# A change to a kernel

A Trainium2 kernel in raw Bass. Each change is traced through the code before it is run; then its result is given, and at the end why.

## The inputs

From the reference program:

~~~python
kernel_name = 'mk_adaln_d1_jaxref_r4_555c22'
~~~

The reference program's inputs, by name, type and shape:

~~~text
L0_attn_x: float32 [4, 512, 512]
L0_attn_Wq: float32 [512, 2048]
L0_attn_bq: float32 [2048]
L0_attn_Wk: float32 [512, 2048]
L0_attn_bk: float32 [2048]
L0_attn_Wv: float32 [512, 2048]
L0_attn_bv: float32 [2048]
L0_attn_Wo: float32 [2048, 512]
L0_attn_bo: float32 [512]
L0_ffn_gate_weight: float32 [8, 512]
L0_ffn_w_gate: float32 [8, 352, 512]
L0_ffn_w_up: float32 [8, 352, 512]
L0_ffn_w_down: float32 [8, 512, 352]
L0_ffn_sw_gate: float32 [704, 512]
L0_ffn_sw_up: float32 [704, 512]
L0_ffn_sw_down: float32 [512, 704]
L0_c: float32 [4, 512]
L0_wmod: float32 [512, 3072]
~~~

## The kernel

This version passes the check below. Parts that the changes do not touch are left out, as marked.

~~~python
from contextlib import ExitStack
import numpy as np
import concourse.bass as bass
from concourse import mybir
F32 = mybir.dt.float32
F32R = mybir.dt.float32r
I32 = mybir.dt.int32
U32 = mybir.dt.uint32
ALU = mybir.AluOpType
ACT = mybir.ActivationFunctionType
AX_X = mybir.AxisListType.X
P = 128
D = 512
DC = D // P
# ... lines 15 to 24 left out
E = 8
F = 352
FC = 3
FK = [P, P, F - 2 * P]
NX = E + 2
WG, WU, WD = 0, DC * F, 2 * DC * F
WE = 2 * DC * F + FC * D
NCH = 4 * NIT
CH = NX * WE // NCH
NSLOT = 2 * NT + E - 1
NB1 = 6
NB2 = NT - NB1
R0 = NT + NB1
Z0 = R0 + NSLOT
NJ = Z0 + NB2
# ... lines 40 to 43 left out
W0 = WE + DC * E
W1 = 2 * W0
C_SEED = 7
def h2_stored(b):
    return 16 * (2 + 2 * b)
# ... lines 49 to 54 stand in the diff
def out_banks(m):
    return [4, 5, 6, 7] if isinstance(m, int) and m == NIT - 1 else [1, 0, 1, 0]
ROUTES = [slice(0, NT - TT), slice(NT - TT, NT)]
ROW_AT = [r * (r + 1) // 2 * P for r in range(TT)]
# ... lines 59 to 71 left out
K_NO = {v: k for k, v in enumerate([v for v, (i, _) in enumerate(HALVES) if UNITS[i][0] == "k"])}
NK = len(K_NO)
Q_NO = {what: k for k, what in enumerate(
# ... lines 75 to 83 left out
assert MOD_DONE in K_NO and MOD_DONE > max(MOD_AFTER) + 2
# ... lines 85 to 95 left out
def chunks_of(p, b, first):
    if first:
        return 0, 2
    if isinstance(p, int) and p == HP - 1 and b:
        return 0, 0
    return (-2, 2, 7, 12)[b], (4, 5, 5, 4)[b]
def stage1_order(plain, half):
    plain(0)
    plain(1)
    half(0)
    plain(2)
    plain(3)
    for v in range(1, NV):
        half(v)
COEFS = [("iota", NT * E), ("keep", E * NT), ("edges", E * NT), ("one_e", E), ("tiles", NSLOT * E),
         ("lane", P), ("slot_tile", NOH), ("token", NT)]
COEF_AT = {name: sum(w for _, w in COEFS[:i]) for i, (name, _) in enumerate(COEFS)}
COEF_W = sum(w for _, w in COEFS)
def coefficients():
    e, t, j = np.arange(E), np.arange(NT), np.arange(NSLOT)
# ... lines 116 to 125 left out
    flat = np.concatenate([np.asarray(rows[name], np.float32) for name, _ in COEFS])
# ... lines 127 to 129 left out
def adaln_layer(nc, x, wq, bq, wk, bk, wv, bv, wo, bo, gate_t, wexp, c_t, wmod, ident_in, causal_in,
                tri_in, coef_in, out):
    ctx = ExitStack()
    with ctx:
# ... lines 134 to 143 left out
        wx_hi_d = dram("experts_hi", (P, NX * WE))
        wx_lo_d = dram("experts_lo", (P, NX * WE))
        rows_d = dram("ffn_rows", (N, D))
        y_d = dram("slot_results", (NSLOT * P, D))
        bank = [ctx.enter_context(nc.psum_tensor(f"bank{i}", [P, T], F32)) for i in range(8)]
# ... lines 149 to 181 left out
        mod_early = sbuf(s1m, "mod_early", [P, 2, DC, D])
# ... lines 183 to 263 left out
        xt_hi = sbuf(s3, "xt_hi", [P, 2, DC, P], F32R)
        xt_lo = sbuf(s3, "xt_lo", [P, 2, DC, P], F32R)
# ... lines 266 to 276 left out
        w_hi = sbuf(s3, "w", [P, W1 + W0 + WE], F32R)
        w_lo = w_hi[:, W0:]
        ht_hi = sbuf(s3, "ht_hi", [P, FC, P], F32R)
        ht_lo = sbuf(s3, "ht_lo", [P, FC, P], F32R)
# ... lines 281 to 296 left out
        ids = sbuf(s3, "slot_tokens", [P, NSLOT], U32)
        j_le = sbuf(s3, "j_le", [P, NSLOT, E])
        j_f = sbuf(s3, "j_f", [P, 6, NSLOT + 1])
        j_u = sbuf(s3, "j_u", [P, 3, NSLOT], U32)
        tab = sbuf(s3, "tab", [P, 6, NSLOT], I32)
        s3.close()
        g_hi, g_lo = (w[:, 0:WUA].rearrange("p (c n) -> p c n", c=DC)[:, :, F:WGA] for w in (w_hi, w_lo))
# ... lines 304 to 308 left out
        modw_ld = {0: sem("modw_ld0"), 3: sem("modw_ld_later"), 2: sem("modw_ld2")}
        modw_ld[4] = modw_ld[5] = modw_ld[3]
# ... lines 311 to 410 left out
        ht_ok = sem("ht_ok")
        y_full = sem("y_full")
        y_gb = sem("y_gb")
        y_add = sem("y_add")
        y_ev = sem("y_ev")
# ... lines 416 to 427 left out
        ids_ok = sem("slot_tokens_ok")
        g_ld = [sem(f"g_ld{i}") for i in range(TT)]
        f_w1 = sem("f_w1")
        tile_eq_ok = sem("tile_eq_ok")
# ... lines 432 to 437 stand in the diff
            for s, v in waits:
                eng.wait_ge(s, v)
        def turned_bank(b, i):
            return (2 + i, 4 + i, 4 + i % 2, (4, 5, 6, 3)[i])[b]
# ... lines 442 to 458 left out
        wmod_v = wmod.rearrange("(c p) n -> p c n", p=P)
# ... lines 460 to 475 left out
        def _(sp):
            sp.dma_start(c_in[:, :, :], c_t.rearrange("(c p) b -> p c b", p=P)).then_inc(c_ld, 16)
            def mod_weights(m, to):
                sp.dma_start(to, wmod_v[:, :, m * D:(m + 1) * D]).then_inc(modw_ld[m], 16)
# ... lines 480 to 483 left out
            mod_weights(0, stage[0])
            for t in range(TT):
                sp.dma_start(x_in[:, t, :], x_t[:, t, :]).then_inc(x0_ld[t], 16)
            for k in range(2):
                sp.dma_start(stage[1][:, 2 * k:2 * k + 2, :], wmod_v[:, 2 * k:2 * k + 2, D:2 * D]).then_inc(mod1_ld[k], 16)
            sp.dma_start(ident[:, :], ident_in).then_inc(const_ld, 16)
            sp.dma_start(causal[:, :], causal_in).then_inc(const_ld, 16)
            sp.dma_start(bq_c[:, :], bq).then_inc(const_ld, 16)
# ... lines 492 to 499 stand in the diff
            sp.dma_start(xs[2], x_t[:, 2 * TT:3 * TT, :]).then_inc(x_ld[1], 16)
            sp.dma_start(xs[3], x_t[:, 3 * TT:4 * TT, :]).then_inc(x_ld[2], 16)
            raw_weights(1)
            sp.wait_ge(mod_full, 4)
            mod_weights(5, w_x)
# ... lines 505 to 509 left out
            def store_h(k):
                sp.wait_ge(hlo_ok, 2 * TT * (k + 1))
                for which, part in enumerate((h_hi, h_lo)):
                    sp.dma_start(h_d[k, which], part[:, (2 * k + 1) * DC:(2 * k + 1) * DC + 2, :].bitcast(F32))                      .then_inc(h_st, 16)
            def load_h(k):
                for which, part in enumerate((h_hi, h_lo)):
# ... lines 516 to 524 left out
            def half(v):
                i, s = HALVES[v]
                kind, pair = UNITS[i]
                if v in RAW:
                    sp.wait_ge(ul_ok, 2 * (RAW[v] - 2) + 1)
                    sp.wait_ge(sum_ok, 4 * (RAW[v] - 1))
                    raw_weights(RAW[v])
                if v == 4:
                    sp.wait_ge(mod_ev, MOD_EV[5])
                    mod_weights(4, w_x)
                b0, b1 = 2 * s, 2 * s + 1
                if kind == "q":
                    for ready, b, h, slot in (((half_ok, sum_count(v, C22)), b1, 1, 3),
                                              ((half_ok, sum_count(v, C11)), b0, 0, 0),
                                              ((half_ok, sum_count(v, C12)), b1, 0, 1),
                                              ((half_ok, sum_count(v, C21)), b0, 1, 2)):
                        sp.wait_ge(*ready)
                        store_q(b, pair * 2 + h, slot)
                else:
                    kv = K_NO[v]
                    for k, (done, count, b, h) in enumerate(((k22_ok, kv + 1, b1, 1), (kl_ok, 3 * kv + 1, b0, 0),
                                                             (kl_ok, 3 * kv + 2, b1, 0), (kl_ok, 3 * kv + 3, b0, 1))):
                        e = ring_slot(4 * kv + k)
                        sp.wait_ge(done, count)
                        sp.dma_start(k_d[pair * B + b, :, :, h, :], ring[e].bitcast(F32)).then_inc(k_st[e], 16)
                        if v == NV - 1 and k == 0:
                            first_loads()
                if v in MOD_AFTER:
                    store_mod(MOD_AFTER[v])
                if v == 3:
                    sp.dma_start(bo_b[:, :], bo.to_broadcast([P, D])).then_inc(bo_ld, 16)
                if v == NV - 3:
                    sp.wait_ge(w_full, 7 * (NV - 2))
                    sp.dma_start(wv_raw[:, :, :], wv_v[:, :, 0:2 * P]).then_inc(wv_ld, 16)
                    for e in range(3):
                        sp.wait_ge(k_st[e], 16 * ring_uses(e, 16))
                    sp.dma_start(k_even[:, :, :, :].bitcast(F32).rearrange("p k h t -> p (k h t)"), k_v[:, 0, :])\
                      .then_inc(k_ld[0], 16)
                    for s in range(4):
                        sp.wait_ge(q_st[s], 16 * len(Q_NO))
                    load_q(0, 0)
                if v == NV - 2:
                    load_h(0)
                    sp.wait_ge(wv_ok, 1)
                    sp.wait_ge(q_ld, 16)
                    sp.dma_start(q_early[:, :, :], q_v[:, 1, :, 0:64]).then_inc(q_ld, 16)
# ... lines 571 to 582 left out
            stage1_order(plain, half)
# ... lines 584 to 595 left out
            def store_h2(b, lo=0, hi=TT):
                sp.wait_ge(h2_ok, b * TT + hi)
                sp.dma_start(rows_t[:, b * TT + lo:b * TT + hi, :], h2[:, lo:hi, :]).then_inc(h2_st, 16)
# ... lines 599 to 602 left out
            def load_shared(k, at, end):
                src = slice(E * WE + at, E * WE + end)
                for w, wx_d in ((w_hi, wx_hi_d), (w_lo, wx_lo_d)):
                    if k == 0:
                        sp.dma_start(w[:, 0:WUA].bitcast(F32).rearrange("p (c n) -> p c n", c=DC)[:, :, 0:F],
                                     wx_d[:, src].rearrange("p (c n) -> p c n", c=DC)).then_inc(we_ld[k], 16)
                    else:
                        to = slice(at + DC * E, end + DC * E)
                        sp.dma_start(w[:, to].bitcast(F32), wx_d[:, src]).then_inc(we_ld[k], 16)
            def step(p, b, first, last):
                n = p * B + b
                tail = b - 1 if isinstance(p, int) and p == HP - 1 else -1
# ... lines 615 to 637 left out
                if b == 1 and not (isinstance(p, int) and p == HP - 1):
                    nxt = (p + 1) * 2 * P
                    sp.wait_ge(wv_ok, p + 1)
                    sp.dma_start(wv_raw[:, :, :], wv_v[:, :, bass.ds(nxt, 2 * P)]).then_inc(wv_ld, 16)
# ... lines 642 to 659 left out
                if last:
# ... lines 661 to 665 left out
                    sp.wait_ge(v_full, NIT * 2)
                    for k in range(2):
                        sp.wait_ge(ch_st[k], 16 * NCH)
                    load_shared(0, WG, WU)
# ... lines 670 to 678 stand in the diff
            load_xr(3)
            def load_w(e, s):
                sp.dma_start(w_hi[:, s * W1:s * W1 + WE].bitcast(F32), wx_hi_d[:, e * WE:(e + 1) * WE]).then_inc(w_ld[s], 16)
                sp.dma_start(w_lo[:, s * W1:s * W1 + WE].bitcast(F32), wx_lo_d[:, e * WE:(e + 1) * WE]).then_inc(w_ld[s], 16)
# ... lines 683 to 710 left out
            sp.wait_ge(y_full, NT)
            load_w(0, 0)
            for m in range(NT + 4, R0):
                load_xin(m)
            sp.wait_ge(tab_ok, 1)
            def routed(r, k):
                n = r + R0
                nxt = sp.value_load(tab[0:1, 3, bass.ds(r, 1)], min_val=1, max_val=E + 1)
                load = [sp.value_load(tab[0:1, 4 + s, bass.ds(r, 1)], min_val=0, max_val=1) for s in range(2)]
                if not (isinstance(r, int) and r == 0):
                    store_y(r - 1, (k + 1) % 2)
                wait_apart(sp, (y_full, n))
                for s in range(2):
                    with sp.If(load[s]):
                        sp.dma_start(w_hi[:, s * W1:s * W1 + WE].bitcast(F32), wx_hi_d[:, bass.ds(nxt * WE, WE)])\
                          .then_inc(w_ld[s], 16)
                        sp.dma_start(w_lo[:, s * W1:s * W1 + WE].bitcast(F32), wx_lo_d[:, bass.ds(nxt * WE, WE)])\
                          .then_inc(w_ld[s], 16)
            def store_y(r, s):
                sp.wait_ge(y_ev, r + 1)
# ... lines 731 to 733 left out
            with sp.Fori(1, NSLOT // 2) as j:
                for k in range(2):
                    routed(j * 2 + k, k)
            routed(NSLOT - 1, 0)
            store_y(NSLOT - 1, 0)
            for i, t in enumerate(GATHER):
# ... lines 740 to 743 left out
        def _(pool):
# ... lines 745 to 749 left out
            def sums(i):
# ... lines 751 to 755 left out
                pool.tensor_tensor(s_raw[:, 2], w11, w21, ALU.subtract).then_inc(sum_ok, 1)
                pool.wait_ge(sum_ok, k + 1)
                pool.tensor_tensor(s_raw[:, 1], s_raw[:, 0], w11, ALU.subtract).then_inc(sum_ok, 1)
                pool.wait_ge(sum_ok, k + 3)
                pool.tensor_tensor(s_raw[:, 3], w12, s_raw[:, 1], ALU.subtract).then_inc(sum_ok, 1)
# ... lines 761 to 773 left out
            def run(what, base):
                for k, (raw, hi, lo, waits, done) in enumerate(what):
                    wait_apart(pool, *waits)
                    pool.tensor_copy(hi, raw).then_inc(split_hi, 1)
                    pool.wait_ge(split_hi, base + (k + 1))
                    pool.tensor_tensor(lo, raw, hi.bitcast(F32), ALU.subtract).then_inc(done, 1)
            def half(v):
                if v in SUMS:
                    sums(SUMS[v])
                if v in K_NO:
                    if v == NV - 1:
                        pool.wait_ge(w_full, 7 * NV)
                        run([(q_in[:, 0], q_nat_hi[:, 0], q_nat_lo[:, 0], [(q_ld, 16)], q_ok),
                             (q_in[:, 1], q_nat_hi[:, 1], q_nat_lo[:, 1], [], q_ok)], 0)
                    for k, src in ((1, e1_s), (2, ct[0]), (3, ct[1])):
                        n = 4 * K_NO[v] + k
                        e = ring_slot(n)
                        pool.wait_ge(kh_ok, n + 1)
                        pool.tensor_tensor(ring[e][:, 1, :], src, ring[e][:, 0, :].bitcast(F32),
                                           ALU.subtract).then_inc(kl_ok, 1)
            def base_of(p, b, first):
                if isinstance(p, int) and p == HP - 1 and b:
# ... lines 796 to 799 left out
            stage1_order(lambda b: None, half)
# ... lines 801 to 813 left out
            def c_rows(b, t):
                row, n = h2[:, t, :], b * TT + t + 1
                pool.wait_ge(c_xa, n)
                pool.tensor_tensor(row, row, mods[:, b, 2, :], ALU.mult).then_inc(c_scaled, 1)
                pool.wait_ge(c_scaled, n)
                pool.tensor_tensor(row, row, mods[:, b, 1, :], ALU.add).then_inc(h2_ok, 1)
# ... lines 820 to 836 left out
            def step(p, b, first, last):
# ... lines 838 to 840 left out
                at_end = isinstance(p, int) and p == HP - 1
                tail = b - 1 if at_end else -1
                k = [base]
                def split(raw, hi, lo, waits, done):
                    run([(raw, hi, lo, waits, done)], k[0])
# ... lines 846 to 889 left out
                if tail == 1:
                    loaded(1)
                    c_pre(1, [0])
                    c_rows(0, 0)
                    c_rows(0, 1)
                    c_pre(1, range(1, TT))
                if tail == 2:
                    c_rows(0, 2)
                    c_rows(0, 3)
# ... lines 899 to 905 left out
            def add_y(t, n, s):
                wait_apart(pool, (y_gb, n + 1))
# ... lines 908 to 911 left out
            c_rows(1, 0)
            c_rows(1, 1)
# ... lines 914 to 953 left out
            def gather_x(r):
                n = r + R0
# ... lines 956 to 961 left out
            for n in range(NT + 3, R0 - 2):
# ... lines 963 to 965 left out
            def weights_ready(r):
                loads = [pool.value_load(tab[0:1, 1 + s, bass.ds(r, 1)], min_val=32, max_val=32 * E)
                         for s in range(2)]
                own = [] if isinstance(r, int) and r == 0 else [(w_ready, r)]
# ... lines 970 to 974 left out
            add_shared(R0 - 2)
            add_shared(R0 - 1)
            for r in range(2, NSLOT):
                if r + 1 < NSLOT:
                    gather_x(r + 1)
                weights_ready(r)
            for s in range(2):
                pool.wait_ge(y_st[s], 16 * ((NSLOT + 1 - s) // 2))
            for i, t in enumerate(GATHER):
                if i >= TT:
                    pool.wait_ge(*finished(i - TT))
                if i == 2:
                    pool.wait_ge(y_full, Z0 + 1)
                for c, rows in enumerate((xr, h2)):
                    pool.indirect_dma_start(
                        out=rows[:, i % TT, :], out_offset=None, in_=y_d,
                        in_offset=bass.IndirectOffsetOnAxis(ap=pos_i[:, c, t:t + 1], axis=0),
                        bounds_check=NSLOT * P - 1, oob_is_err=True).then_inc(g_ld[i % TT], 16)
        @block.scalar
        def _(act):
            act.wait_ge(c_ld, 16)
            act.activation(c_silu[:, :, :], c_in[:, :, :], ACT.Silu).then_inc(silu_c, 1)
            for m in range(2):
                act.wait_ge(mod_full, m + 1)
                act.activation(mod_row[m], bank[(6, 0)[m]][0:B, :], ACT.Copy).then_inc(mod_ev, 1)
# ... lines 1000 to 1009 left out
            def high(b, i):
                act.wait_ge(*hidden_ok(b, i))
                act.activation(h_hi[:, b * DC:(b + 1) * DC, i * P:(i + 1) * P], hr[:, b % 2, :, i * P:(i + 1) * P],
                               ACT.Copy).then_inc(hhi_ok, 1)
            def t_high(k, parts):
                for j in parts:
# ... lines 1016 to 1019 left out
                    act.activation(t_part(j, k, 0), t_raw(j), ACT.Copy).then_inc(t_hi_ok, 1)
            def unit_high(i):
# ... lines 1022 to 1027 left out
                act.activation(nat[0][s], raw[i % 2], ACT.Copy).then_inc(uh_ok, 1)
                act.wait_ge(sum_ok, 4 * i + 4)
                act.activation(s_w[0][s], s_raw, ACT.Copy).then_inc(uh_ok, 1)
# ... lines 1031 to 1045 left out
            act.activation(mod_raw, bank[7][32:32 + B, :], ACT.Copy)
            act.activation(mod_row[3], bank[6][0:B, :], ACT.Copy).then_inc(mod_ev, 1)
# ... lines 1048 to 1066 left out
            def bias_rows(b):
                act.activation(acc[:, b * TT:(b + 1) * TT, :], bo_b[:, :].unsqueeze(1).to_broadcast([P, TT, D]),
                               ACT.Copy).then_inc(acc_ok, 1)
            def half(v):
                i, s = HALVES[v]
                kind, pair = UNITS[i]
                if v:
                    act.wait_ge(half_ok, sum_count(v - 1, C11))
                    if v - 1 in K_NO:
                        act.wait_ge(kl_ok, 3 * K_NO[v - 1] + 1)
                else:
                    act.wait_ge(wq0_ok, 1)
                act.wait_ge(w_full, 7 * v + 1)
                act.activation(e1_s, bank[half_banks(v)[0]][:, :], ACT.Copy).then_inc(e1_ok, 1)
                if v in PREPARE:
                    unit_high(PREPARE[v])
                if v == 0:
                    batch(2)
                    act.wait_ge(mod_full, MOD_ORDER.index(5) + 1)
                    act.activation(mod_raw5, bank[7][0:B, :], ACT.Copy).then_inc(mod_ev, 1)
                if v == NV - 3:
                    act.wait_ge(bo_ld, 16)
                    act.wait_ge(ul_ok, 2 * NU)
                    bias_rows(0)
                if v == NV - 2:
                    act.activation(ln_rs0[:, 0, 0:1], ident[:, 0:1], ACT.Exp)
                if kind == "k":
                    for k, (done, src) in enumerate(((C22, g_s), (C11, e1_s), (C12, ct[0]), (C21, ct[1]))):
                        n = 4 * K_NO[v] + k
                        e = ring_slot(n)
                        if ring_uses(e, n):
                            act.wait_ge(k_st[e], 16 * ring_uses(e, n))
                        elif e == 3:
                            act.wait_ge(mod_st, 3 * 16)
                        elif n == 0:
                            act.wait_ge(t_ok, 8)
                        act.wait_ge(half_ok, sum_count(v, done))
                        act.activation(ring[e][:, 0, :], src, ACT.Copy).then_inc(kh_ok, 1)
            stage1_order(plain, half)
            stage1_over(act)
            def step(p, b, first, last):
# ... lines 1108 to 1120 left out
                def normalise(i, m):
                    h, rows = i // 3, S_PARTS[i % 3]
                    act.wait_ge(inv_ok, m * 6 + (i + 1))
                    for r in rows:
                        part = prob[:, h, ROW_AT[r]:ROW_AT[r] + (r + 1) * P]
                        ins = act.activation(part, part, ACT.Copy, scale=row_inv[:, h, r:r + 1])
                    ins.then_inc(p_ok, 1)
                def v_part(g):
# ... lines 1129 to 1131 left out
                    act.activation(v_hi[:, 2 * g:2 * g + 2, :], bank[g][:, :].rearrange("p (i n) -> p i n", i=2),
                                   ACT.Copy).then_inc(v_hi_ok, 1)
                def pt_part(h, g):
# ... lines 1135 to 1137 left out
                    act.activation(pt_hi[:, h, PT_AT[g]:PT_AT[g] + PT_LEN[g]], bank[PT_BANKS[g]][:, 0:PT_LEN[g]],
                                   ACT.Copy).then_inc(pt_hi_ok, 1)
                def o_part(h):
                    free = [(wo_full, n * TT)] if h == 0 and not first else []
                    wait_apart(act, *free, (o_full, n * 2 + (h + 1)))
# ... lines 1143 to 1162 left out
                else:
                    v_part(0)
                    if last:
                        c_rows(0, 0)
                    normalise(1, n)
                    for i in range(2, 5):
                        exps(i, n)
                        if last and i == 2:
                            c_rows(0, 1)
# ... lines 1172 to 1180 left out
                if last:
                    xt_part(0, 0)
                    c_rows(0, 2)
                if first:
                    for e in range(4):
                        act.wait_ge(k_st[e], 16 * ring_uses(e, 4 * NK))
# ... lines 1187 to 1198 stand in the diff
                act.wait_ge(c_seed, (b + 1) * C_SEED)
                if b:
                    act.wait_ge(h2_st, h2_stored(b - 1))
                act.activation(h2[:, t, :], acc[:, b * TT + t, :], ACT.Identity, scale=rstd[:, t:t + 1],
                               bias=nt1[:, t:t + 1]).then_inc(c_xa, 1)
            def xt_part(n, s):
                act.wait_ge(xt_full, n + 1)
                act.activation(xt_hi[:, s], bank[2][:, :].rearrange("p (c n) -> p c n", c=DC), ACT.Copy)\
                   .then_inc(xt_hi_ok, 1)
            walk_steps(act, step)
            def job(n, s, prev, nxt, tile=None, route=False):
                act.wait_ge(gt_full, n + 1)
                if route:
                    act.activation(lg[:, bass.ds(n, 1), :], bank[0][:, F:WGA].unsqueeze(1), ACT.Copy).then_inc(lg_ok, 1)
                act.activation(gate_s[:, s, :], bank[0][:, 0:F], ACT.Silu).then_inc(silu_ok, 1)
                if prev:
                    ht_part(n - 1)
                if nxt:
                    if not (isinstance(n, int) and n == 0):
                        act.wait_ge(up_full, n)
                    xt_part(n + 1, 1 - s)
                if tile is not None:
                    load_xin(n + 3, 1 - s, tile)
                if prev == "routed":
# ... lines 1223 to 1230 stand in the diff
                if not (isinstance(m, int) and m < R0 + 2):
                    act.wait_ge(y_st[s], (m - (R0 + s)) * 8)
                act.activation(y_sb[:, s, :], bank[4 + s][:, :], ACT.Copy).then_inc(y_ev, 1)
            def weigh_first(i):
                act.wait_ge(g_ld[i % TT], 32 * (i // TT + 1))
                act.activation(xr[:, i % TT, :], xr[:, i % TT, :], ACT.Copy,
# ... lines 1237 to 1243 left out
            for n in range(NT):
                job(n, n % 2, "shared" if n else None, n > 0, route=True)
                if n in ROWS_AT:
                    b, t = ROWS_AT[n]
                    c_rows(b, t)
                    c_rows(b, t + 1)
# ... lines 1250 to 1252 left out
            for n in range(NT, R0):
                job(n, n % 2, "shared", True)
            job(R0, 0, "shared", True)
            act.wait_ge(y_add, R0)
            job(R0 + 1, 1, "routed", True)
            for n in range(R0 + 2, Z0 - 3):
                job(n, n % 2, "routed", True)
            for n in range(Z0 - 3, Z0):
                job(n, n % 2, "routed", True, NB1 + n + 3 - Z0)
            for n in range(Z0, NJ):
                k = n - Z0
                job(n, n % 2, "routed" if k == 0 else "shared", n + 1 < NJ, NB1 + k + 3 if n + 3 < NJ else None)
# ... lines 1265 to 1267 left out
            ht_part(NJ - 1)
        @block.tensor
        def _(pe):
# ... lines 1271 to 1276 left out
                return ins
            pe.wait_ge(idle_ok, 1)
            for _ in range(4):
                pe.matmul(bank[5][:, :], q_out[:, 0, 0:P], q_out[:, 0, :], start=True, stop=True)
            pe.wait_ge(silu_c, 1)
# ... lines 1282 to 1288 stand in the diff
                    if m == 1 and c % 2 == 0:
                        pe.wait_ge(mod1_ld[c // 2], 16)
                    ins = pe.matmul(bank[to][0:B, :], c_silu[:, c, :], w[:, c, :], start=(c == 0), stop=(c == DC - 1))
                ins.then_inc(mod_full, 1)
            def transposes(b, i):
# ... lines 1294 to 1309 left out
                pe.wait_ge(mod_ev, m + 1)
                for c in range(DC):
                    ins = pe.transpose(bank[7][:, (m * DC + c) * B:(m * DC + c + 1) * B],
                                       mod_row[m][:, c * P:(c + 1) * P], ident[0:B, 0:B])
            ins.then_inc(modt_full, 1)
# ... lines 1315 to 1323 stand in the diff
                    if c == DC - 1:
                        ins.then_inc(mod_full, 1)
            PLAIN_FREE = [[None] * 4, [(q_ev, j + 1) for j in range(4)],
                          [reader(0, 2), reader(0, 3), reader(0, 4), (mod_ev, MOD_EV["raw5"])],
                          [reader(0, 5), reader(0, 6), (q_ev, 12), (q_ev, 9)]]
# ... lines 1329 to 1344 left out
            def half(v):
# ... lines 1346 to 1348 left out
                if v == 0:
                    free = [(mod_ev, 3), (modc_ok, 2)] + [(q_ev, 5 + j) for j in range(4)] + [reader(0, 0)]
                else:
                    free = []
                    for j in range(7):
                        m = 7 * (v - 1) + j - 8
                        free.append(reader(m // 7 + 1, m % 7) if m >= 0 else
# ... lines 1356 to 1363 left out
                def t_rows(j):
                    hi, lo = (t_part(j, s, which) for which in range(2))
                    return [(hi[:, c, :], lo[:, c, :]) for c in range(2)]
                def product(j, ws, ms):
                    if free[j]:
                        pe.wait_ge(*free[j])
# ... lines 1370 to 1399 left out
            stage1_order(plain, half)
            assert half_banks(NV - 1) == [7, 0, 1, 2, 4, 5, 3]
# ... lines 1402 to 1411 left out
            def step(p, b, first, last):
                n = p * B + b
                def scores(i, m, s):
# ... lines 1415 to 1424 left out
                    for r in rows:
# ... lines 1426 to 1428 left out
                        for k, (a, key) in enumerate(((q_hi, 0), (q_hi, 1), (q_lo, 0))):
# ... lines 1430 to 1432 left out
                def values(t):
# ... lines 1434 to 1440 left out
                    rows = slice(t * P, (t + 1) * P)
# ... lines 1442 to 1446 left out
                def turn(h):
                    pe.wait_ge(p_ok, n * 6 + (3 * h + 3))
                    for g, blocks in enumerate(PT_GROUPS):
# ... lines 1450 to 1460 left out
                def weigh(h):
                    if not first:
                        pe.wait_ge(o_ok, n * 2 + (h - 1))
                    for g, blocks in enumerate(PT_GROUPS):
                        pe.wait_ge(pt_ok, n * 6 + (3 * h + g + 1))
                        pe.wait_ge(v_ok, n * 2 + (1 if g == 0 else 2))
                        for k, at in blocks:
                            w = (TT - k) * P
                            cols = slice(PT_AT[g] + at, PT_AT[g] + at + w)
                            vals = slice(h * P, (h + 1) * P)
                            for q, (a, m) in enumerate(((v_hi, pt_hi), (v_hi, pt_lo), (v_lo, pt_hi))):
# ... lines 1472 to 1474 left out
                def project(i):
                    if not first:
                        free = [None, (v_ok, n * 2 + 1), (wo_add, n * TT - 3), (wo_add, n * TT - 2)][i]
                        out_tile(n - 1, p if b > 0 else p - 1, i, free)
# ... lines 1479 to 1517 left out
            def turn_rows(n, s, rows_in):
                pe.wait_ge(*rows_in)
                if not (isinstance(n, int) and n == 0):
# ... lines 1521 to 1524 left out
            def loaded(m, s, gathered):
                if gathered or isinstance(m, int) and R0 <= m < Z0:
                    return xg_ld[s], (m - R0 - s) * 8 + 16
                if isinstance(m, int) and m >= Z0:
                    return xin_ld[s], R0 * 8 + (m - Z0) // 2 * 16 + 16
                return xin_ld[s], (m - s) * 8 + 16
            walk_steps(pe, step)
            def half(n, s, wofs, which, route):
                if which == 0:
                    pe.wait_ge(xt_ok, n + 1)
                if not (isinstance(n, int) and n == 0):
                    pe.wait_ge((silu_ok, mid_ok)[which], n)
                at = (WG, WUA if route else WU)[which]
                width = WGA if route and which == 0 else F
                mm3(bank[which][:, 0:width],
                    [(xt_hi[:, s, c, :], xt_lo[:, s, c, :], w_hi[:, wcol(wofs, at + c * width, width)],
                      w_lo[:, wcol(wofs, at + c * width, width)]) for c in range(DC)])\
                    .then_inc((gt_full, up_full)[which], 1)
            def wcol(wofs, at, width):
                if isinstance(wofs, int):
                    return slice(wofs + at, wofs + at + width)
                return bass.ds(wofs + at, width)
            def turn_mid(m, s):
                pe.wait_ge(mid_ok, m + 1)
                if not (isinstance(m, int) and m == 0):
                    pe.wait_ge(ht_ok, m)
                for f in range(FC):
# ... lines 1552 to 1557 stand in the diff
                    pe.wait_ge(*free)
                mm3(bank[4 + s][:, :],
                    [(ht_hi[0:FK[f], f, :], ht_lo[0:FK[f], f, :], w_hi[0:FK[f], wcol(wofs, at + f * D, D)],
                      w_lo[0:FK[f], wcol(wofs, at + f * D, D)]) for f in range(FC)]).then_inc(y_full, 1)
            def job(n, s, wofs, prev_ofs, route=False, prev=True, nxt=True, free=None, up_ld=None, prev_at=WD,
                    gathered=False, amid=None, ahead=None):
                half(n, s, wofs, 0, route)
                if up_ld:
                    pe.wait_ge(*up_ld)
                if prev:
                    turn_mid(n - 1, 1 - s)
                half(n, s, wofs, 1, route)
                if amid:
                    amid()
                if nxt:
                    turn_rows(n + 1, 1 - s, loaded(n + 1, 1 - s, gathered))
                if ahead:
                    ahead()
                if prev:
                    down(n - 1, 1 - s, prev_ofs, free, prev_at)
            def last_out(i, h):
                for k, (a, w) in enumerate(((o_hi, wo_hi), (o_hi, wo_lo), (o_lo, wo_hi))):
# ... lines 1580 to 1594 left out
            half(0, 0, 0, 0, True)
            pe.wait_ge(we_ld[1], 32)
            half(0, 0, 0, 1, True)
            pe.wait_ge(wo_add, NIT * TT)
            job(1, 1, 0, 0, route=True, free=(we_ld[2], 32), prev_at=WDA)
            job(2, 0, 0, 0, route=True, prev_at=WDA)
            job(3, 1, 0, 0, route=True, free=(y_gb, 1), prev_at=WDA)
            with pe.Fori(2, NT // 2) as j:
                for k in range(2):
                    job(j * 2 + k, k, 0, 0, route=True, free=(y_gb, j * 2 + (k - 2)), prev_at=WDA)
# ... lines 1605 to 1614 left out
            job(NT, 0, W1, 0, free=(y_gb, NT - 2), prev_at=WDA)
# ... lines 1616 to 1621 left out
            for n in range(NT + 1, R0):
                job(n, n % 2, W1, W1, free=(y_gb, n - 2),
# ... lines 1624 to 1630 left out
            def next_offset(r):
                if r < NSLOT:
                    at.append(offset(r))
            for r in range(NSLOT):
                n = r + R0
                pe.wait_ge(w_ready, r + 1)
                job(n, r % 2, at[r], at[r - 1] if r else W1, free=(y_gb, n - 2) if r < 3 else (y_ev, r - 2),
# ... lines 1638 to 1648 stand in the diff
            def link(ins):
                dc[0] += 1
                ins.then_inc(dchain, 1)
                dve.wait_ge(dchain, dc[0])
# ... lines 1653 to 1673 left out
            def normalise(b):
# ... lines 1675 to 1681 left out
                for i in range(TT):
                    dve.tensor_scalar(xs[b][:, i, :], xs[b][:, i, :], ln_mv[:, b, i, 0:1], rstd[:, i:i + 1],
                                      ALU.subtract, ALU.mult).then_inc(xn_ok, 1)
# ... lines 1685 to 1693 left out
            def h_low(b, i):
                dve.wait_ge(hhi_ok, b * TT + (i + 1))
                to = (slice(None), slice(b * DC, (b + 1) * DC), slice(i * P, (i + 1) * P))
                dve.tensor_tensor(h_lo[to], hr[:, b % 2, :, i * P:(i + 1) * P], h_hi[to].bitcast(F32), ALU.subtract)\
                    .then_inc(hlo_ok, 1)
            def t_sums(k):
                h11, h21, h12, h22 = hr[:, 0, 0:2], hr[:, 0, 2:4], hr[:, 1, 0:2], hr[:, 1, 2:4]
                dve.wait_ge(hlo_ok, 2 * TT * (k + 1))
                dve.tensor_tensor(h12, h12, h11, ALU.subtract).then_inc(t_sum, 1)
                dve.wait_ge(t_sum, 4 * k + 1)
                dve.tensor_tensor(h22, h22, h12, ALU.subtract).then_inc(t_sum, 1)
                dve.wait_ge(t_sum, 4 * k + 2)
                dve.tensor_tensor(h11, h22, h11, ALU.subtract).then_inc(t_sum, 1)
                dve.tensor_tensor(h21, h21, h22, ALU.subtract).then_inc(t_sum, 1)
                dve.wait_ge(t_sum, 4 * k + 4)
            def t_low(k, parts):
                for j in parts:
                    dve.wait_ge(t_hi_ok, 4 * k + (2, 3, 4, 1).index(j) + 1)
                    dve.tensor_tensor(t_part(j, k, 1), t_raw(j), t_part(j, k, 0).bitcast(F32),
                                      ALU.subtract).then_inc(t_ok, 1)
            def unit_low(i):
                s = (i + 1) % 2
                dve.wait_ge(uh_ok, 2 * i + 1)
                dve.tensor_tensor(nat[1][s], raw[i % 2], nat[0][s].bitcast(F32), ALU.subtract).then_inc(ul_ok, 1)
            def sums_low(i):
                s = (i + 1) % 2
                dve.wait_ge(uh_ok, 2 * i + 2)
                dve.tensor_tensor(s_w[1][s], s_raw, s_w[0][s].bitcast(F32), ALU.subtract).then_inc(ul_ok, 1)
# ... lines 1722 to 1732 left out
            dve.tensor_tensor(wq0_lo, stage[2], wq0_hi.bitcast(F32), ALU.subtract).then_inc(wq0_ok, 1)
# ... lines 1734 to 1746 left out
            def half(v):
# ... lines 1748 to 1756 left out
                def free(slot):
# ... lines 1758 to 1777 left out
                free(3)
# ... lines 1779 to 1786 left out
                free(0)
                dve.wait_ge(w_full, 7 * v + 5)
                total(d11, p2, ba, e1_s)
                if kind == "k":
# ... lines 1791 to 1793 left out
                    dve.tensor_tensor(ring[e][:, 1, :], g_s, ring[e][:, 0, :].bitcast(F32),
                                      ALU.subtract).then_inc(k22_ok, 1)
                free(1)
# ... lines 1797 to 1801 left out
                free(2)
# ... lines 1803 to 1809 left out
                if v == NV - 2:
                    dve.wait_ge(wv_ld, 16)
                    link(dve.tensor_copy(wv_hi[:, :, :], wv_raw[:, :, :]))
                    dve.tensor_tensor(wv_lo[:, :, :], wv_raw[:, :, :], wv_hi[:, :, :].bitcast(F32), ALU.subtract)\
# ... lines 1814 to 1828 left out
            stage1_order(plain, half)
            stage1_over(dve)
            def low(dst, src, hi, bias, done):
                if bias is None:
                    dve.tensor_tensor(dst, src, hi.bitcast(F32), ALU.subtract).then_inc(done, 1)
                else:
                    dve.scalar_tensor_tensor(out=dst, in0=src, scalar=bias, in1=hi.bitcast(F32),
                                             op0=ALU.add, op1=ALU.subtract).then_inc(done, 1)
            def step(p, b, first, last):
                n = p * B + b
                def maxima(i, m):
# ... lines 1840 to 1856 left out
                    cols = slice(rows[0], rows[-1] + 1)
                    dve.tensor_scalar(neg_max[:, h, cols], row_max[:, h, cols], -SCALE, None,
                                      ALU.mult).then_inc(s_neg, 1)
                def invert(i, m):
                    h, rows = i // 3, S_PARTS[i % 3]
                    dve.wait_ge(s_exp, m * 6 + (i + 1))
                    cols = slice(rows[0], rows[-1] + 1)
# ... lines 1864 to 1868 left out
                def pt_part(h, g):
                    dve.wait_ge(pt_hi_ok, n * 6 + (3 * h + g + 1))
                    cols = slice(PT_AT[g], PT_AT[g] + PT_LEN[g])
# ... lines 1872 to 1878 left out
                norm2 = isinstance(p, int) and p == HP - 1 and b == 2
# ... lines 1880 to 1957 left out
            def gate_columns():
                dve.wait_ge(const_ld, 16 * 8)
                link(dve.tensor_copy(g_hi[:, :, :], g_raw[:, :, :]))
                dve.tensor_tensor(g_lo[:, :, :], g_raw[:, :, :], g_hi[:, :, :].bitcast(F32), ALU.subtract)\
                    .then_inc(g_ok, 1)
            def xt_part(n, s):
                dve.wait_ge(xt_hi_ok, n + 1)
                low(xt_lo[:, s], bank[2][:, :].rearrange("p (c n) -> p c n", c=DC), xt_hi[:, s], None, xt_ok)
# ... lines 1966 to 1974 stand in the diff
            def y_part(m, s, b):
                dve.wait_ge(y_full, m + 1)
                if not (isinstance(m, int) and m < 2):
                    dve.wait_ge(y_add, m - 1)
                dve.tensor_tensor(y_sb[:, s, :].unsqueeze(1), bank[4 + s][:, :].unsqueeze(1),
                                  gb_row(b), ALU.mult).then_inc(y_gb, 1)
            def job(n, s, prev, nxt, b_prev=None, after_xt=None, after_mid=None, after_ht=None):
                if prev:
                    ht_part(n - 1)
                if after_ht:
                    after_ht()
                dve.wait_ge(up_full, n + 1)
                dve.wait_ge(silu_ok, n + 1)
                if not (isinstance(n, int) and n < 2):
                    dve.wait_ge(ht_full, n - 1)
                dve.tensor_tensor(h_mid[:, s, :], gate_s[:, s, :], bank[1][:, 0:F], ALU.mult).then_inc(mid_ok, 1)
                if after_mid:
                    after_mid()
                if nxt:
                    xt_part(n + 1, 1 - s)
                if after_xt:
                    after_xt()
                if prev == "shared":
                    y_part(n - 1, 1 - s, b_prev)
# ... lines 1999 to 2009 left out
            def shared_job(n, after_xt=None, after_mid=None, after_ht=None):
                job(n, n % 2, "shared" if n else None, n > 0, b_prev=(n - 1) % NT // TT, after_xt=after_xt,
                    after_mid=after_mid, after_ht=after_ht)
            for n in range(NT - 4):
                b = {2: 2, 6: 3}.get(n)
# ... lines 2015 to 2024 left out
            def less_max(tiles):
                dve.wait_ge(lg_ok, tiles.stop)
                link(dve.tensor_reduce(r1[:, 0, tiles], lg[:, tiles, :], AX_X, ALU.max))
                dve.tensor_tensor(ra[:, tiles, :], lg[:, tiles, :], bt(r1[:, 0, tiles], tiles),
                                  ALU.subtract).then_inc(rt_sub, 1)
# ... lines 2030 to 2069 left out
            def first_tiles():
                link(dve.tensor_tensor_scan(e1[:, 2, :], cf("one_e", E), e1[:, 1, :], 0.0, ALU.mult, ALU.add))
                link(dve.tensor_tensor(e1[:, 3, :], e1[:, 2, :], e1[:, 1, :], ALU.subtract))
                link(dve.tensor_tensor(cum_et[:, :, :], cum_et[:, :, :], cnt_et[:, :, :], ALU.subtract))
# ... lines 2074 to 2094 left out
            def lanes(c, half_):
                tiles = slice(half_ * (NT // 2), (half_ + 1) * (NT // 2))
# ... lines 2097 to 2100 left out
            def slot_tokens():
                dve.wait_ge(ids_full, 1)
                dve.tensor_copy(ids[:, :], bank[6][:, 0:NSLOT]).then_inc(ids_ok, 1)
            def begun():
                tiles = cf("tiles", NSLOT * E, "p (j e) -> p j e", dict(e=E))
                first_ = e1[:, 3, :].unsqueeze(1).to_broadcast([P, NSLOT, E])
# ... lines 2107 to 2114 left out
            def table():
# ... lines 2116 to 2118 left out
                link(dve.tensor_tensor(j_f[:, 4, 1:], count, j_f[:, 0, 0:NSLOT], ALU.subtract))
                link(dve.tensor_scalar(tab[:, 0, :], j_f[:, 3, 1:], -1.0, 1.0, ALU.mult, ALU.add))
                link(dve.tensor_tensor(j_f[:, 5, 1:], count, odd, ALU.subtract))
# ... lines 2122 to 2125 left out
                dve.tensor_tensor(tab[:, 4, :], j_f[:, 4, 1:], tab[:, 5, :], ALU.subtract).then_inc(tab_ok, 1)
# ... lines 2127 to 2160 left out
            job(R0, 0, "shared", True, b_prev=(R0 - 1 - NT) // TT)
            job(R0 + 1, 1, "routed", True)
            for n in range(R0 + 2, Z0):
                job(n, n % 2, "routed", True)
# ... lines 2165 to 2170 left out
            def add_last(i):
                a = h2[:, i % TT, :]
                k = GATHER[i] - NB1
                dve.wait_ge(y_full, Z0 + k + 1)
                dve.tensor_tensor(a, a, bank[4 + (Z0 + k) % 2][:, :], ALU.add).then_inc(y_gb, 1)
                dve.wait_ge(y_gb, R0 + k + 1)
# ... lines 2177 to 2186 left out
            for n in range(Z0, NJ - 1):
                k = n - Z0
                job(n, n % 2, "routed", True)
# ... lines 2190 to 2192 left out
            job(NJ - 1, (NJ - 1) % 2, "routed", False)
# ... lines 2194 to 2197 left out
            ht_part(NJ - 1)
            both(NT - 2)
            dve.wait_ge(y_full, NJ)
            link(dve.tensor_tensor(a, bank[4 + (NJ - 1) % 2][:, :], gb, ALU.mult))
            dve.tensor_tensor(acc[:, NT - 1, :], acc[:, NT - 1, :], a, ALU.add).then_inc(f_ok, 1)
def _experts(w_gate, w_up, w_down, sw_gate, sw_up, sw_down):
    out = np.zeros((P, NX, WE), w_gate.dtype)
    for e in range(NX):
        if e < E:
            g, u, d = w_gate[e], w_up[e], w_down[e]
        else:
            part = slice((e - E) * F, (e - E + 1) * F)
# ... lines 2210 to 2243 left out
~~~

## The check

Each version is built for the chip and then run in the instruction-level simulator with its race detector on. The run must end, and the outputs must be finite and agree with the reference within bounds. A version can fail by a data race, a semaphore race, a deadlock, NaN or inf, wrong values, a read of memory that it has not written, or a refusal by the build. The simulator fills memory that was never written with NaN and refuses most reads of bytes that still belong to an earlier tile.

## Change 1, to the kernel above

~~~diff
--- before.py
+++ after.py
@@ -49,6 +49,7 @@
 SCALE = float(1.0 / np.sqrt(np.float32(P)))
 MASKED = -(2.0 ** 100)
 EPS = 1e-5
+assert NJ % 2 == 1
 assert CH * NCH == NX * WE and NSLOT % 2 == 1 and R0 % 2 == 0 and NB1 % 2 == 0 and F == sum(FK)
 GATHER = [t for k in range(NB1) for t in (NB1 + k, k)] + list(range(2 * NB1, NT))
 TOKENS_AT = [NT + 3, NT + 4]
@@ -432,6 +433,10 @@
         f_ok = sem("f_ok")
         out_st = sem("out_st")
         block = ctx.enter_context(nc.Block())
+        def ht_buffers(m):
+            if isinstance(m, int) and m == NJ - 1:
+                return xt_hi[:, 1], xt_lo[:, 1]
+            return ht_hi[:, :, :], ht_lo[:, :, :]
         def wait_apart(eng, *waits):
             waits = [(s, v if isinstance(v, int) else eng.to_reg(v)) for s, v in waits]
             eng.wait_ge(c_ld, 16)
@@ -492,8 +497,10 @@
             sp.dma_start(bk_c[:, :], bk).then_inc(const_ld, 16)
             sp.dma_start(bv_c[:, :], bv).then_inc(const_ld, 16)
             sp.dma_start(stage[2], wq_v[:, :, 0:D]).then_inc(wq0_ld, 16)
-            mod_weights(3, mod_early[:, 0])
-            mod_weights(2, mod_early[:, 1])
+            for half_, done in enumerate((modw_ld[3], modw_ld[2])):
+                chunks_ = slice(2 * half_, 2 * half_ + 2)
+                for k, m in enumerate((3, 2)):
+                    sp.dma_start(mod_early[:, k, chunks_, :], wmod_v[:, chunks_, m * D:(m + 1) * D]).then_inc(done, 16)
             sp.dma_start(xs[1], x_t[:, TT:2 * TT, :]).then_inc(x_ld[0], 16)
             sp.wait_ge(mod_full, 1)
             raw_weights(0)
@@ -670,9 +677,9 @@
                     load_xr(tail)
                     load_shared(1, WU, WD)
                     store_h2(0, 2, TT)
+                    load_shared(2, WD, WE)
                     sp.wait_ge(h2_st, 32)
                     load_xin(2)
-                    load_shared(2, WD, WE)
                     load_xin(3)
             walk_steps(sp, step)
             load_mods(3)
@@ -1187,12 +1194,12 @@
                 o_part(0)
                 if not last:
                     exps(0, n + 1)
-                else:
-                    c_rows(0, 3)
                 o_part(1)
                 if not last:
                     exps(1, n + 1)
                     normalise(0, n + 1)
+                else:
+                    c_rows(0, 3)
             def load_xin(m, s, tile):
                 act.dma_start(xin[:, s, :].unsqueeze(1), rows_t[:, bass.ds(tile, 1), :]).then_inc(xin_ld[s], 16)
             def c_rows(b, t):
@@ -1223,8 +1230,9 @@
                     y_part(n - 1, 1 - s)
             def ht_part(m):
                 act.wait_ge(ht_full, m + 1)
+                hi, _ = ht_buffers(m)
                 for f in range(FC):
-                    ins = act.activation(ht_hi[0:FK[f], f, :], bank[3][0:FK[f], f * P:(f + 1) * P], ACT.Copy)
+                    ins = act.activation(hi[0:FK[f], f, :], bank[3][0:FK[f], f * P:(f + 1) * P], ACT.Copy)
                 ins.then_inc(ht_hi_ok, 1)
             def y_part(m, s):
                 act.wait_ge(y_full, m + 1)
@@ -1282,7 +1290,7 @@
             MOD_FREE = {3: (mod_ev, 1), 2: (modc_ok, 2), 5: reader(0, 1), 4: (s_exp, 3)}
             def mod_piece(m, w, to):
                 if m != 1:
-                    pe.wait_ge(modw_ld[m], {5: 32, 4: 48}.get(m, 16))
+                    pe.wait_ge(modw_ld[m], {5: 48, 4: 64}.get(m, 16))
                 if m in MOD_FREE:
                     pe.wait_ge(*MOD_FREE[m])
                 for c in range(DC):
@@ -1315,9 +1323,10 @@
             for i in range(1, TT):
                 transposes(0, i)
             for m in (3, 2):
-                pe.wait_ge(modw_ld[m], 16)
                 pe.wait_ge(*MOD_FREE[m])
             for c in range(DC):
+                if c % 2 == 0:
+                    pe.wait_ge(modw_ld[(3, 2)[c // 2]], 32)
                 for k in range(2):
                     ins = pe.matmul(bank[6 + k][32 * k:32 * k + B, :], c_silu[:, c, :], mod_early[:, k, c, :],
                                     start=(c == 0), stop=(c == DC - 1))
@@ -1552,6 +1561,13 @@
                     ins = pe.transpose(bank[3][0:FK[f], f * P:(f + 1) * P],
                                        h_mid[:, s, f * P:f * P + FK[f]], ident[:, :])
                 ins.then_inc(ht_full, 1)
+            def down_chunks(m, s, chunks_):
+                hi, lo = ht_buffers(m)
+                for f in chunks_:
+                    for k, (a, w) in enumerate(((hi, w_hi), (hi, w_lo), (lo, w_hi))):
+                        ins = pe.matmul(bank[4 + s][:, :], a[0:FK[f], f, :], w[0:FK[f], wcol(0, WD + f * D, D)],
+                                        start=(f == 0 and k == 0), stop=(f == FC - 1 and k == 2))
+                return ins
             def down(m, s, wofs, free, at=WD):
                 pe.wait_ge(ht_ok, m + 1)
                 if free:
@@ -1638,11 +1654,20 @@
                     gathered=r + 1 < NSLOT, ahead=lambda: next_offset(r + 1))
             pe.wait_ge(w_ld[0], 32 * (E // 2 + 1))
             job(Z0, 1, 0, at[NSLOT - 1], free=(y_ev, NSLOT - 2))
-            for n in range(Z0 + 1, NJ):
+            for n in range(Z0 + 1, NJ - 1):
                 k = n - Z0
-                job(n, n % 2, 0, 0, nxt=n + 1 < NJ, free=(y_ev, NSLOT + k - 2) if k < 3 else (y_gb, R0 + k - 2))
-            turn_mid(NJ - 1, (NJ - 1) % 2)
-            down(NJ - 1, (NJ - 1) % 2, 0, (y_gb, R0 + NB2 - 2))
+                job(n, n % 2, 0, 0, free=(y_ev, NSLOT + k - 2) if k < 3 else (y_gb, R0 + k - 2))
+            half(NJ - 1, 0, 0, 0, False)
+            turn_mid(NJ - 2, 1)
+            half(NJ - 1, 0, 0, 1, False)
+            pe.wait_ge(ht_ok, NJ - 1)
+            pe.wait_ge(y_gb, R0 + NB2 - 3)
+            down_chunks(NJ - 2, 1, [0])
+            turn_mid(NJ - 1, 0)
+            down_chunks(NJ - 2, 1, [1, 2]).then_inc(y_full, 1)
+            pe.wait_ge(ht_ok, NJ)
+            pe.wait_ge(y_gb, R0 + NB2 - 2)
+            down_chunks(NJ - 1, 0, range(FC)).then_inc(y_full, 1)
         @block.vector
         def _(dve):
             dc = [0]
@@ -1966,9 +1991,10 @@
             walk_steps(dve, step)
             def ht_part(m):
                 dve.wait_ge(ht_hi_ok, m + 1)
+                hi, lo = ht_buffers(m)
                 for f in range(FC):
-                    ins = dve.tensor_tensor(ht_lo[0:FK[f], f, :], bank[3][0:FK[f], f * P:(f + 1) * P],
-                                            ht_hi[0:FK[f], f, :].bitcast(F32), ALU.subtract)
+                    ins = dve.tensor_tensor(lo[0:FK[f], f, :], bank[3][0:FK[f], f * P:(f + 1) * P],
+                                            hi[0:FK[f], f, :].bitcast(F32), ALU.subtract)
                 ins.then_inc(ht_ok, 1)
             def gb_row(b):
                 return mods[:, bass.ds(b, 1), 3, :]
~~~

### Trace

1. The diff, in order.
 - A new assert requires NJ odd.
 - `ht_buffers(m)` returns `xt_hi[:, 1], xt_lo[:, 1]` for m = NJ-1 and the ht tiles otherwise.
 - SP loads the weights of modulations 3 and 2 in four DMAs, by chunk halves, on `modw_ld[3]` and `modw_ld[2]`.
 - SP issues `load_shared(2, WD, WE)` before the `h2_st` wait and `load_xin(2)`.
 - ACT runs `c_rows(0, 3)` after `o_part(1)` in the last step.
 - ACT and DVE `ht_part` take their buffers from `ht_buffers`.
 - PE thresholds become 48 and 64, and chunk-wise waits of 32 are added.
 - PE gets `down_chunks` and an unrolled tail on banks 0, 1, 3, 4 and 5, with `y_full`, `ht_ok` and `y_gb`.

2. Constants. TT and DC are 4, and the tile count uses four batches, so NT = 16. Then R0 = 22, NSLOT = 39, Z0 = 61, NB2 = 10 and NJ = 71. The assert holds. More generally, the old assert makes R0 and NB1 even and NSLOT odd, so Z0 is odd. NT = R0 - NB1 and NB2 = NT - NB1 are even, so NJ is odd. Job 70 uses slot 0 and job 69 uses slot 1.

3. Modulation loads. Half 0 writes chunks 0:2 of both k = 0 (m = 3) and k = 1 (m = 2), with +16 twice on `modw_ld[3]`. Half 1 does the same for chunks 2:4 on `modw_ld[2]`. At c = 0 PE waits for `modw_ld[3]` at 32, and at c = 2 for `modw_ld[2]` at 32. Chunks 1 and 3 are covered by the preceding waits. Each of the four regions is therefore loaded before it is read. The Trainium skill's DMA page warns that two DMAs in flight on one semaphore can fill each other's count. Here 32 is the full sum of both DMAs, so no partial count satisfies it.

4. Can a later DMA on `modw_ld[3]` help meet that 32? `modw_ld[5]` and `modw_ld[4]` are the same semaphore. `mod_weights(5, w_x)` follows `sp.wait_ge(mod_full, 4)`. Two counts come from m = 0 and 1, and the other two from the c = DC-1 matmuls after both waits. So the DMA for 5 starts after the 32 wait has passed and brings 48. Modulation 4 brings 64 and is issued at v == 4 behind `mod_ev` of 5. The new dictionary `{5: 48, 4: 64}` matches, and m = 0 keeps 16. The count is closed.

5. `load_shared(2)` moves earlier. It writes words WD+32 to WE+32, which is 2848 to 4384, of both w_hi and w_lo. The removed predecessors are `h2_st >= 32` and whatever `load_xin(2)` waits on. The former covers stores that read h2 rows, a separate live tensor, so it does not guard w. It still stands before `load_xin(2)`, the reader of `rows_d`. The wait inside `load_xin` is left out of the print. Still before the DMA are `v_full` at NIT*2, the `ch_st` waits at 16*NCH that complete the DRAM chunks being read, and `store_h2(0, 2, TT)` with `h2_ok >= 4`.

6. What does `h2_ok >= 4` prove now? Pool's `c_rows(0, 3)` waits for `c_xa` at 4, and ACT raises that after `o_part(1)`, which waited for `o_full` at n*2+2. So the load follows both weighings of the last step, a stronger order than before. Old tenants of the w bytes read by values, turns or weighings are thus behind it. The overlay map is not printed, so a later tenant cannot be fully excluded.

7. Does the `c_rows` move close a cycle? ACT at `o_part(1)` needs PE `weigh(1)`, hence `p_ok`, `pt_ok` and `v_ok`. ACT issued its `normalise` and `pt_part` work earlier in the step. Pool may sit in `c_rows(0, 3)` waiting for `c_xa` 4, but that call comes after Pool's printed splits for the step. A cycle would need PE or DVE to wait for `c_xa` 4 or h2 data before `weigh(1)`. The printed PE lines of `weigh` and `turn` wait only for p, pt, v and o. `xt_part(0, 0)` on ACT precedes `o_part(0)` and needs `xt_full` 1, which is not changed. The DVE lines are partly left out, and no printed wait closes the loop. The later reuse of `rstd` and `nt1` sits in left-out lines; `c_xa` counts the same reads in the same order.

8. PE tail against the old one. The old job(70) with nxt false ran half 0, `turn_mid(69, 1)`, half 1 and `down(69, 1)` with `y_gb >= R0 + 9 - 2 = 29`. The new threshold is R0 + NB2 - 3 = 29. Then came `turn_mid(70, 0)` and `down(70, 0)` with 30; the new one is R0 + NB2 - 2 = 30. `ht_ok` waits are 70 and 71, as in `down`. The loop now ends at n = 69, whose `turn_rows(70, 0)` still runs. `y_full` gets one increment per job, attached to the last matmul of each group, so it still reaches 71.

9. Accumulation. Bank 5 is started by f = 0, k = 0, stays open over `turn_mid(70)` and stops at f = 2, k = 2. `turn_mid` writes bank 3 only. The Trainium skill's PSUM page says a first matmul clears bits only in its own bank, so the open group in bank 5 survives. Operands are `ht_hi[0:96, 2, :]` and `w[0:96, WD+1024:WD+1536]` for f = 2, the same products as the old `down` at offset 0. The types are F32R on both sides, so the operands are legal.

10. ht buffers. After `ht_full` 71, ACT writes the high part of job 70 while chunks 1 and 2 of job 69 may still read ht_hi. Job 70 goes to `xt_hi[:, 1]`, so no bytes are shared. The old content of slot 1 is job 69's transposed rows, read by half(69, 1, ...) twice, before `turn_mid(70)` on PE. The TensorE page says MATMULs complete in program order, so `ht_full` 71 covers them. DVE's own reads of `xt_hi[:, 1]` lie behind `xt_ok`, on which half(69) waited. Job 70's xt sits in slot 0. Shape [P, 4, P] takes f = 0..2.

11. `xt_lo[:, 1]` is written by DVE after `ht_hi_ok` 71, behind the same chain, and PE reads both after `ht_ok` 71. Bank 3 at `turn_mid(70)` is guarded by `ht_ok` 70, so DVE has finished with job 69 there.

12. Deadlock in the tail. `turn_mid(70)` needs `mid_ok` 71, from DVE job(70), which needs `up_full` 71, `silu_ok` 71 and `ht_full` 69. PE has issued both halves before it. `y_full` 70 now comes after `turn_mid(70)`. Any `y_full` 70 wait in DVE's left-out lines lies after job(70), where `mid_ok` 71 is already raised. The wait for 29 concerns `add_last` of job 67, before DVE's job(70). No cycle appears.

13. Forecast: a pass is expected. The riskiest new access is the write of `xt_hi[:, 1]` by the last `ht_part`, closed by `act.wait_ge(ht_full, m + 1)` behind PE's in-order reads. What remains open is the left-out wait of `load_xin` and the overlay of w.

Verdict before the run: it passes the check (chance of passing: 84 in 100).

### Result

The version passed the check.

## Why change 1 passed

A near version failed with a data race:

~~~text
RaceCondition: Single-core race (core 0)
WRITE(ht_hi) without proper synchronization with prior op READ(ht_hi) which is PE instruction #8809, but this WRITE is only synchronized with PE instructions through #8807.
Prior Instruction I-17276 :  PE Matmult out=[dt.float32@bank5_set:[[512, 128], [1, 512]]] in=[dt.float32r@w_set+7712:[[17504, 128], [1, 512]], dt.float32r@ht_hi_set+128:[[384, 128], [1, 128]]] start_tensor_calc=False stop_tensor_calc=False tile_size=(128, 128) tile_position=(0, 0) 
Current Instruction I-5278 : ACT Activation out=[dt.float32r@ht_hi_set+128:[[384, 128], [1, 128]]] in=[dt.float32@bank3_set+128:[[512, 128], [1, 128]], 0, 1, 0] func=ActivationFunctionType.Copy 
~~~

From that version to this one:

~~~diff
--- before.py
+++ after.py
@@ -434,4 +434,8 @@
         out_st = sem("out_st")
         block = ctx.enter_context(nc.Block())
+        def ht_buffers(m):
+            if isinstance(m, int) and m == NJ - 1:
+                return xt_hi[:, 1], xt_lo[:, 1]
+            return ht_hi[:, :, :], ht_lo[:, :, :]
         def wait_apart(eng, *waits):
             waits = [(s, v if isinstance(v, int) else eng.to_reg(v)) for s, v in waits]
@@ -1227,6 +1231,7 @@
             def ht_part(m):
                 act.wait_ge(ht_full, m + 1)
+                hi, _ = ht_buffers(m)
                 for f in range(FC):
-                    ins = act.activation(ht_hi[0:FK[f], f, :], bank[3][0:FK[f], f * P:(f + 1) * P], ACT.Copy)
+                    ins = act.activation(hi[0:FK[f], f, :], bank[3][0:FK[f], f * P:(f + 1) * P], ACT.Copy)
                 ins.then_inc(ht_hi_ok, 1)
             def y_part(m, s):
@@ -1558,6 +1563,7 @@
                 ins.then_inc(ht_full, 1)
             def down_chunks(m, s, chunks_):
+                hi, lo = ht_buffers(m)
                 for f in chunks_:
-                    for k, (a, w) in enumerate(((ht_hi, w_hi), (ht_hi, w_lo), (ht_lo, w_hi))):
+                    for k, (a, w) in enumerate(((hi, w_hi), (hi, w_lo), (lo, w_hi))):
                         ins = pe.matmul(bank[4 + s][:, :], a[0:FK[f], f, :], w[0:FK[f], wcol(0, WD + f * D, D)],
                                         start=(f == 0 and k == 0), stop=(f == FC - 1 and k == 2))
@@ -1986,7 +1992,8 @@
             def ht_part(m):
                 dve.wait_ge(ht_hi_ok, m + 1)
+                hi, lo = ht_buffers(m)
                 for f in range(FC):
-                    ins = dve.tensor_tensor(ht_lo[0:FK[f], f, :], bank[3][0:FK[f], f * P:(f + 1) * P],
-                                            ht_hi[0:FK[f], f, :].bitcast(F32), ALU.subtract)
+                    ins = dve.tensor_tensor(lo[0:FK[f], f, :], bank[3][0:FK[f], f * P:(f + 1) * P],
+                                            hi[0:FK[f], f, :].bitcast(F32), ALU.subtract)
                 ins.then_inc(ht_ok, 1)
             def gb_row(b):
~~~

The weak place is the tail, where `turn_mid(NJ - 1, 0)` now stands between `down_chunks(NJ - 2, 1, [0])` and `down_chunks(NJ - 2, 1, [1, 2])`. Its `ht_full` increment releases ACT's last `ht_part` while PE still has chunks 1 and 2 of job 69 to read.

The near version wrote that last part into `ht_hi` itself. Its message shows this pair: ACT writes `ht_hi_set+128`, chunk 1, which PE #8809 reads. The matmul's other operand, `w_set+7712`, is 4384 + 2816 + 512, which is `w_lo` at chunk 1, so #8809 is the second product of chunk 1. The write was ordered only through #8807, likely the last transpose, which carries `ht_full`.

Here `return xt_hi[:, 1], xt_lo[:, 1]` sends job 70 elsewhere, and ACT, PE and DVE all take it through `ht_buffers`. Slot 1 is free: both `half` calls of job 69 precede `turn_mid(NJ - 1, 0)` on PE, and the Trainium skill's TensorE page says MATMULs complete in program order. DVE's reads of `xt_hi[:, 1]` end before `xt_ok`. Job 70's own rows use slot 0.

Before the change, `down(69, 1)` was issued before `turn_mid(70, 0)`, so the same increment covered every read. The deciding rule, that a semaphore increment orders only what precedes it, comes from the code and the message.

On a chip. No chip run of this version is shown, and a pass in the simulator leaves that open.

The trace in hindsight. The forecast was right. Step 10 decided it: it names the reads of chunks 1 and 2 still pending after `ht_full` 71 and shows that `xt_hi[:, 1]` is free. Step 11 does the same for `xt_lo[:, 1]` and bank 3. 

Steps 5 to 7 and 12 rest partly on left-out lines: the wait inside `load_xin`, the tenants of the w bytes, the other waits in the last attention step, and where DVE waits for `y_full` 70. The pass settles these for the simulator's run: no race on w was reported and no cycle formed. Step 6's "a stronger order than before" cannot be fully shown, since the removed wait inside `load_xin` is not printed.

To carry over. When a PE tail issues the next transposes before the previous matmuls have finished reading their operands, check that the buffer released by the transposes' semaphore is not the one those later matmuls read. If another buffer is borrowed, check that all its readers come before that semaphore and that every engine switches to it.
